# A change to a kernel

A Trainium2 kernel in raw Bass. Each change is traced through the code before it is run; then its result is given, and at the end why.

## The inputs

From the reference program:

~~~python
kernel_name = 'mk_adaln_ffn_d1_seqx_r8_42eab4'
~~~

The reference program's inputs, by name, type and shape:

~~~text
x: float32 [64, 32, 512]
cond_128: float32 [64, 128]
L0_cond_W0: float32 [128, 128]
L0_cond_b0: float32 [128]
L0_cond_W1: float32 [128, 128]
L0_cond_b1: float32 [128]
L0_cond_W2: float32 [128, 8]
L0_cond_b2: float32 [8]
L0_cond_weight: float32 [8, 32, 32, 1]
L0_cond_bias_k: float32 [8, 32]
L0_ffn_gate_w: float32 [512, 8]
L0_ffn_up_w: float32 [512, 1024]
L0_ffn_down_w: float32 [1024, 512]
L0_ffn_fc1_w: float32 [512, 256]
L0_ffn_fc2_w: float32 [256, 512]
L0_ffn_expert_w: float32 [256, 256]
L0_ffn_ln_gamma: float32 [512]
L0_ffn_ln_beta: float32 [512]
~~~

## The kernel

This version passes the check below. Parts that the changes do not touch are left out, as marked.

~~~python
import concourse.bass as bass
from concourse import mybir
from contextlib import ExitStack
def adaln_ffn_kernel(
    nc: bass.Bass,
    x: bass.AP,
    mlp: bass.AP,
    kernels: bass.AP,
    latents: bass.AP,
    experts: bass.AP,
    up_w: bass.AP,
    down_w: bass.AP,
    affine: bass.AP,
    out: bass.AP,
):
    fp32 = mybir.dt.float32
    f32r = mybir.dt.float32r
    ALU = mybir.AluOpType
    ACT = mybir.ActivationFunctionType
    AX = mybir.AxisListType
    NB, C, HID = x.shape
    D = mlp.shape[0]
    K = mlp.shape[1] - NB - 2 * D - 2
    LO, K2 = slice(0, K), 2 * K
    ONE_BITS = 0x3F800000
    INT = up_w.shape[1]
    LAT = experts.shape[0]
    NE = latents.shape[1] - LAT
    P = 128
    G = P // C
    NT = NB // G
    TB = 4
    TOK = TB * P
    NBLK = NT // TB
    HC, IC, LC = HID // P, INT // P, LAT // P
    FIRST, REST = slice(0, LAT + HID // 2), slice(LAT + HID // 2, LAT + HID)
    EPS = 1e-5
    WB = 4
    UP_COLS = [(0, 1), (1, 1), (2, 2), (4, 2), (6, 2)]
    DNC = IC // 4
    UP_BANK = [m % WB for m in range(IC)]
    LAT_BANK = [0, 1]
    GATE_BANK = 2
    MIX_BANK = [3, 5, 7, 0]
    MIX0_BANK = [2, 3, 4, 5]
    x_v = x.rearrange("(n g) c h -> (g c) n h", g=G)
    out_v = out.rearrange("(n g) c h -> (g c) n h", g=G)
    up_v = up_w.rearrange("(k p) n -> p k n", p=P)
# ... lines 49 to 52 left out
    aggb_dram = nc.dram_tensor("aggb_dram", (NB * C,), fp32).ap()
    ctx = ExitStack()
    with ctx:
        def sb(name, shape, dt=fp32):
            return ctx.enter_context(nc.sbuf_tensor(name, shape, dt))
        def sem(name):
            return ctx.enter_context(nc.semaphore(name))
# ... lines 60 to 72 left out
        lat_lo = sb("lat_lo", [P, LC, TOK], f32r)
        x_cur = sb("x_cur", [P, TB, HID])
        h_full = sb("h_full", [P, 2, TOK])
        relu_sq = sb("relu_sq", [P, 2, TOK])
# ... lines 77 to 120 left out
        att_tiles = sb("att_tiles", [P, NT, K])
        att_P = sb("att_P", [P, NT, K])
        hid1 = sb("hid1", [D, NB])
        hid2 = sb("hid2", [D, NB])
# ... lines 125 to 144 left out
        ps = ctx.enter_context(nc.psum_tensor("ps", [P, 8, TOK], fp32))
        H1 = ps[:, 4, 0:2 * NB].rearrange("p (a b) -> p a b", a=2)
        H2 = ps[:, 4, 2 * NB:4 * NB].rearrange("p (a b) -> p a b", a=2)
        LOGIT = ps[0:NB, 2, 0:K]
        ATT_T = ps[0:K2, 4, 256:256 + NB]
        ATT_P = ps[:, 1, 0:NT * K].rearrange("p (t k) -> p t k", k=K)
        WEIGHT_T = ps[:, 5, 0:K * C]
        IDLE = ps[:, 0, 0:2 * P].rearrange("p (a n) -> p a n", a=2)
        GATE = ps[:, GATE_BANK, 0:P].rearrange("p (t r) -> p t r", t=TB)
        FIRST_BIAS = ps[:, 1, :]
        AGGB_ROWS = ps[0:NB, 0, 2 * P:2 * P + C]
        Q = [ps[:, 6, :], ps[:, 7, :]]
        SPREAD = ps[:, 3, 0:P]
        LAST = slice((TB - 1) * P, TB * P)
        lat_scaled = relu_sq[:, :, 0:P]
        def shared(t):
            return ps[:, 4 + t % 2, :]
        def routed(t):
            return ps[:, 6 + t % 2, :]
        def last_shared(half):
            return [shared(TB - 1), ps[:, LAT_BANK[0], :]][half][:, 0:HID // 2]
        mlp_loaded = [sem(f"mlp_loaded{i}") for i in range(2)]
        weight_loaded = sem("weight_loaded")
        bias_loaded = sem("bias_loaded")
        experts_loaded = [sem(f"experts_loaded{i}") for i in range(LC + 1)]
        b2_loaded = sem("b2_loaded")
        x_loaded = sem("x_loaded")
        first_x_loaded = sem("first_x_loaded")
        up_loaded = [sem(f"up_loaded{i}") for i in range(len(UP_COLS))]
        latents_loaded = sem("latents_loaded")
        down_loaded = [sem(f"down_loaded{i}") for i in range(4)]
        affine_loaded = sem("affine_loaded")
        stored = [sem(f"stored{t}") for t in range(TB)]
        zeroed = sem("zeroed")
        const_ready = sem("const_ready")
        dve_const = sem("dve_const")
        warmed = sem("warmed")
        h1_done = sem("h1_done")
        gelu_done = sem("gelu_done")
        h2_done = sem("h2_done")
        logit_done = sem("logit_done")
        max_done = sem("max_done")
        exp_done = sem("exp_done")
        inv_done = sem("inv_done")
        att_done = sem("att_done")
        attT_done = sem("attT_done")
        attT_copied = sem("attT_copied")
        sel_g_ready = sem("sel_g_ready")
        sel_ready = sem("sel_ready")
        weight_t_ready = sem("weight_t_ready")
        repeat_ready = sem("repeat_ready")
        padded = sem("padded")
        logit_ready = sem("logit_ready")
        weightT_done = sem("weightT_done")
        weightT_copied = sem("weightT_copied")
        att_tiles_ready = sem("att_tiles_ready")
        attP_done = sem("attP_done")
        attP_copied = sem("attP_copied")
        first_terms_ready = sem("first_terms_ready")
        first_agg_ready = sem("first_agg_ready")
        next_terms_ready = sem("next_terms_ready")
        next_agg_ready = sem("next_agg_ready")
        q_done = sem("q_done")
        q_hi_ready = sem("q_hi_ready")
        q_lo_ready = sem("q_lo_ready")
        attb_ready = sem("attb_ready")
        attb_hi_ready = [sem(f"attb_hi_ready{i}") for i in range(2)]
        attb_lo_ready = sem("attb_lo_ready")
        rows_done = sem("rows_done")
        rows_copied = sem("rows_copied")
        rows_stored = sem("rows_stored")
        aggb_loaded = sem("aggb_loaded")
        mix0_act = sem("mix0_act")
        mix0_dve = sem("mix0_dve")
        mix0_pool = sem("mix0_pool")
        up_hi_ready = sem("up_hi_ready")
        up_lo_ready = sem("up_lo_ready")
        fc1_hi_ready = sem("fc1_hi_ready")
        fc1_lo_ready = sem("fc1_lo_ready")
        down_hi_ready = sem("down_hi_ready")
        down_lo_ready = sem("down_lo_ready")
        mix_ready = sem("mix_ready")
        mix_done = sem("mix_done")
        h_ready = sem("h_ready")
        h_kept = sem("h_kept")
        bias_spread = sem("bias_spread")
        bias_copied = sem("bias_copied")
        h_hi_ready = sem("h_hi_ready")
        h_lo_ready = sem("h_lo_ready")
        up_done = sem("up_done")
        relu_done = sem("relu_done")
        square_done = sem("square_done")
        sq_hi_ready = sem("sq_hi_ready")
        sq_lo_ready = sem("sq_lo_ready")
        lat_done = sem("lat_done")
        lat_hi_ready = sem("lat_hi_ready")
        lat_lo_ready = sem("lat_lo_ready")
        gate_done = sem("gate_done")
        gate_copied = sem("gate_copied")
        gate_turned = sem("gate_turned")
        top8_done = sem("top8_done")
        top2_done = sem("top2_done")
        routed_done = sem("routed_done")
        scaled_done = sem("scaled_done")
        shared_done = sem("shared_done")
        y_done = sem("y_done")
        spread_done = sem("spread_done")
        spread_copied = sem("spread_copied")
        lat_scaled_ready = sem("lat_scaled_ready")
        last_hi_ready = sem("last_hi_ready")
        last_lo_ready = sem("last_lo_ready")
        stats_done = sem("stats_done")
        eps_added = sem("eps_added")
        mv_done = sem("mv_done")
        rstd_done = sem("rstd_done")
        gamma_done = sem("gamma_done")
        final_done = sem("final_done")
        xbeta_ready = sem("xbeta_ready")
        def wait_past(eng, semaphore, value):
            if not (isinstance(value, int) and value == 0):
                eng.wait_ge(semaphore, value)
        block = ctx.enter_context(nc.Block())
        @block.sync
        def _(sp):
            sp.dma_start(mlp_sb[:, 0:NB + D], mlp[:, 0:NB + D]).then_inc(mlp_loaded[0], 16)
            sp.dma_start(b2_rows[:, :], kernels[0, C * C + C:C * C + C + K].partition_broadcast(NB)
                         ).then_inc(b2_loaded, 16)
            for m in range(LC):
                sp.dma_start(experts_sb[:, m, FIRST], experts_v[:, m, FIRST]).then_inc(experts_loaded[m], 16)
            sp.dma_start(experts_sb[:, :, REST], experts_v[:, :, REST]).then_inc(experts_loaded[LC], 16)
            sp.dma_start(x_cur[:, 0:2, :], x_v[:, 0:2, :]).then_inc(first_x_loaded, 16)
            sp.dma_start(x_cur[:, 2:TB, :], x_v[:, 2:TB, :]).then_inc(x_loaded, 16)
            for i, (m, n) in enumerate(UP_COLS):
                cols = slice(m * P, (m + n) * P)
                sp.dma_start(up_raw[:, :, cols], up_v[:, :, cols]).then_inc(up_loaded[i], 16)
            sp.wait_ge(rows_copied, 1)
            sp.dma_start(aggb_dram.rearrange("(b o) -> b o", o=C), aggb_rows[:, :]).then_inc(rows_stored, 16)
            sp.dma_start(latents_sb[:, :, :], latents_v).then_inc(latents_loaded, 16)
            sp.dma_start(affine_sb[:, :, :], affine.partition_broadcast(P)).then_inc(affine_loaded, 16)
            sp.wait_ge(rows_stored, 16)
            sp.dma_start(agg_b[:, TOK:], aggb_dram[TOK:].partition_broadcast(P)).then_inc(aggb_loaded, 16)
            sp.wait_ge(up_hi_ready, IC)
            sp.wait_ge(up_lo_ready, IC)
            for i in range(4):
                sp.dma_start(down_raw[:, i * DNC:(i + 1) * DNC, :],
                             down_v[:, i * DNC:(i + 1) * DNC, :]).then_inc(down_loaded[i], 16)
            def load_next_x(b):
                sp.wait_ge(mix_done, HC * (b + 1))
                sp.wait_ge(xbeta_ready, b + 1)
                sp.dma_start(x_cur[:, :, :], x_v[:, bass.ds((b + 1) * TB, TB), :]).then_inc(x_loaded, 16)
            def store_block(b, tiles=TB):
                for t in range(tiles):
                    sp.wait_ge(final_done, TB * b + t + 1)
                    sp.dma_start(out_v[:, bass.ds(b * TB + t, 1), :],
                                 out_buf[:, t:t + 1, :]).then_inc(stored[t], 16)
            with sp.Fori(0, NBLK - 1) as b:
                load_next_x(b)
                store_block(b)
            store_block(NBLK - 1, TB - 1)
            for half in (0, 1):
                cols = slice(half * HID // 2, (half + 1) * HID // 2)
                sp.wait_ge(final_done, NT + half)
                sp.dma_start(out_v[:, NT - 1:NT, cols], out_buf[:, TB - 1:TB, cols]).then_inc(stored[TB - 1], 16)
            for t in range(TB - 1):
                sp.wait_ge(stored[t], 16 * NBLK)
            sp.wait_ge(stored[TB - 1], 16 * (NBLK + 1))
        @block.gpsimd
        def _(pool):
            nc.gpsimd.memset(ident[:, :], 0.0).then_inc(zeroed, 1)
            pool.wait_ge(zeroed, 1)
            nc.gpsimd.affine_select(out=ident[:, :], in_=ident[:, :], compare_op=ALU.not_equal, fill=1.0,
                                    base=0, pattern=[[-1, P]], channel_multiplier=1).then_inc(const_ready, 1)
            nc.gpsimd.memset(mix[:, :, :], 0.0).then_inc(const_ready, 1)
            nc.gpsimd.memset(half[:, :], -0.5).then_inc(const_ready, 1)
            nc.gpsimd.memset(bias_rows.bitcast(mybir.dt.uint32), 0).then_inc(const_ready, 1)
            pool.wait_ge(bias_loaded, 16)
            pool.wait_ge(attT_copied, 1)
            for part in (0, 1):
                cols = slice(part * TOK // 2, (part + 1) * TOK // 2)
                seqs = slice(part * TOK // C // 2, (part + 1) * TOK // C // 2)
                nc.gpsimd.tensor_tensor(
                    att_bias[:, cols].rearrange("k (b o) -> k b o", o=C),
                    att_T[:, seqs].unsqueeze(2).to_broadcast([K2, TOK // C // 2, C]),
                    bias_raw.unsqueeze(1).to_broadcast([K2, TOK // C // 2, C]),
                    ALU.mult).then_inc(attb_ready, 1)
            pool.wait_ge(const_ready, 4)
            pool.wait_ge(attb_ready, 2)
            pool.wait_ge(first_agg_ready, 1)
            r = slice((G - 1) * C, G * C)
            nc.gpsimd.tensor_copy(mix[r, 0:2, r], agg[r, 0:2, :]).then_inc(mix0_pool, 1)
            pool.wait_ge(mix0_pool, 1)
            for part in (0, 1):
                cols = slice(part * TOK // 2, (part + 1) * TOK // 2)
                pool.wait_ge(attb_hi_ready[part], 1)
                nc.gpsimd.tensor_tensor(bias_parts[LO, cols], att_bias[LO, cols], bias_parts[LO, cols].bitcast(fp32),
                                        ALU.subtract).then_inc(attb_lo_ready, 1)
            def next_mix(b):
                pool.wait_ge(mix_done, HC * (b + 1))
                pool.wait_ge(xbeta_ready, b + 1)
                pool.wait_ge(next_agg_ready, b + 1)
                for g in range(G):
                    if g > 0:
                        pool.wait_ge(mix_ready, G * b + g)
                    r = slice(g * C, (g + 1) * C)
                    nc.gpsimd.tensor_copy(mix[r, :, r], agg[r, bass.ds((b + 1) * TB, TB), :]).then_inc(mix_ready, 1)
            def x_plus_beta(b):
                pool.wait_ge(x_loaded, 16 * (b + 1))
                pool.wait_ge(final_done, TB * b)
                nc.gpsimd.tensor_tensor(x_beta, x_cur[:, :, :],
                                        beta_b.unsqueeze(1).to_broadcast([P, TB, HID]),
                                        ALU.add).then_inc(xbeta_ready, 1)
            def inverse_deviations(b):
                for t in range(TB):
                    pool.wait_ge(mv_done, 2 * (TB * b + t + 1))
                    nc.gpsimd.tensor_tensor(rstd[:, :], mv[:, 1:2], half[:, :], ALU.pow).then_inc(rstd_done, 1)
            pool.wait_ge(affine_loaded, 16)
            next_mix(0)
            pool.wait_ge(mix_ready, G)
            inverse_deviations(0)
            with pool.Fori(1, NBLK - 1) as b:
                x_plus_beta(b)
                next_mix(b)
                pool.wait_ge(mix_ready, G * (b + 1))
                inverse_deviations(b)
            x_plus_beta(NBLK - 1)
            inverse_deviations(NBLK - 1)
        @block.scalar
        def _(act):
            act.dma_start(weight_raw[:, :, :], weight_v).then_inc(weight_loaded, 16)
            act.dma_start(mlp_sb[:, NB + D:], mlp[:, NB + D:]).then_inc(mlp_loaded[1], 16)
            act.dma_start(bias_sb[:, :], kernels[0:K2, C * C:]).then_inc(bias_loaded, 16)
            act.wait_ge(dve_const, 2)
            nc.scalar.activation(warm[:, :], warm[:, :], ACT.Gelu).then_inc(warmed, 1)
            act.wait_ge(mlp_loaded[1], 16)
            act.wait_ge(h1_done, 1)
            nc.scalar.activation(hid1[:, :], H1[:, 0, :], ACT.Gelu, bias=b0_sb).then_inc(gelu_done, 1)
            act.wait_ge(h2_done, 1)
            nc.scalar.activation(hid2[:, :], H2[:, 0, :], ACT.Gelu, bias=b1_sb).then_inc(gelu_done, 1)
            act.wait_ge(warmed, 1)
            nc.scalar.activation(warm[:, :], warm[:, :], ACT.Exp).then_inc(warmed, 1)
            act.wait_ge(logit_ready, 1)
            act.wait_ge(max_done, 1)
            nc.scalar.activation(att_exp[:, :], logit_sb[:, :], ACT.Exp, bias=neg_max[:, :],
                                 accum_out=exp_sum[:, :]).then_inc(exp_done, 1)
            act.wait_ge(inv_done, 1)
            nc.scalar.mul(att[:, :, :], att_exp[:, :].unsqueeze(1).to_broadcast([NB, 2, K]),
                          exp_inv[:, 0:1]).then_inc(att_done, 1)
            act.wait_ge(attT_done, 1)
            nc.scalar.copy(att_T[:, :], ATT_T).then_inc(attT_copied, 1)
            def split_up(i):
                m, n = UP_COLS[i]
                cols = slice(m * P, (m + n) * P)
                act.wait_ge(up_loaded[i], 16)
                nc.scalar.copy(up_hi[:, :, cols], up_raw[:, :, cols]).then_inc(up_hi_ready, n)
            def q_high(lc):
                act.wait_ge(q_done, lc + 1)
                nc.scalar.copy(q_hi[:, lc, :], Q[lc]).then_inc(q_hi_ready, 1)
            def mix_high(b):
                for c in range(HC):
                    act.wait_ge(h_ready, HC * (b - 1) + c + 1)
                    nc.scalar.copy(h_hi[:, c, :], h_sum[c]).then_inc(h_hi_ready, 1)
            def first_mix_high(c):
                act.wait_ge(h_kept, c + 1)
                nc.scalar.copy(h_hi[:, c, :], h_sum[c]).then_inc(h_hi_ready, 1)
            def bias_high(part):
                cols = slice(part * TOK // 2, (part + 1) * TOK // 2)
                act.wait_ge(attb_ready, part + 1)
                nc.scalar.copy(bias_parts[:, cols], att_bias[:, cols]).then_inc(attb_hi_ready[part], 1)
            def first_mix_tiles(pair):
                act.wait_ge(first_agg_ready, pair + 1)
                for g in ((0, 1, 2), (0, 1))[pair]:
                    r = slice(g * C, (g + 1) * C)
                    ts = slice(2 * pair, 2 * pair + 2)
                    nc.scalar.copy(mix[r, ts, r], agg[r, ts, :]).then_inc(mix0_act, 1)
            act.wait_ge(const_ready, 4)
            bias_high(0)
            first_mix_tiles(0)
            bias_high(1)
            first_mix_tiles(1)
            act.wait_ge(first_terms_ready, 2)
            nc.scalar.copy(att_P[:, :, :], ATT_P).then_inc(attP_copied, 1)
            split_up(0)
            act.wait_ge(bias_spread, 1)
            nc.scalar.copy(agg_b[:, 0:TOK], FIRST_BIAS).then_inc(bias_copied, 1)
            act.wait_ge(rows_done, 1)
            nc.scalar.copy(aggb_rows[:, :], AGGB_ROWS).then_inc(rows_copied, 1)
            split_up(1)
            for c in range(HC):
                first_mix_high(c)
            for i in range(2, len(UP_COLS)):
                split_up(i)
            act.wait_ge(latents_loaded, 16)
            nc.scalar.copy(fc1_hi[:, :, :], fc1_raw).then_inc(fc1_hi_ready, 1)
            def relu_square(b, m):
                act.wait_ge(up_done, IC * b + m + 1)
                wait_past(act, sq_lo_ready, IC * b + max(m - 1, 0))
                nc.scalar.activation(relu_sq[:, m % 2, :], ps[:, UP_BANK[m], :], ACT.Relu).then_inc(relu_done, 1)
                act.wait_ge(relu_done, IC * b + m + 1)
                nc.scalar.activation(relu_sq[:, m % 2, :], relu_sq[:, m % 2, :], ACT.Square).then_inc(square_done, 1)
            def latent_gate(b):
                for lc in range(LC):
                    act.wait_ge(lat_done, LC * b + lc + 1)
                    nc.scalar.copy(lat_hi[:, lc, :], ps[:, LAT_BANK[lc], :]).then_inc(lat_hi_ready, 1)
                act.wait_ge(gate_done, G * (b + 1))
                nc.scalar.copy(gate_rows[:, :, :], GATE).then_inc(gate_copied, 1)
            def scale_routed(b, tiles=TB):
                act.wait_ge(top2_done, b + 1)
                for t in range(tiles):
                    act.wait_ge(routed_done, TB * b + t + 1)
                    wait_past(act, final_done, TB * b + max(t - 1, 0))
                    nc.scalar.mul(y_buf[:, t % 2, :], routed(t), top2[:, t:t + 1]).then_inc(scaled_done, 1)
            def down_high(i):
                ks = slice(i * DNC, (i + 1) * DNC)
                act.wait_ge(down_loaded[i], 16)
                nc.scalar.copy(down_hi[:, ks, :], down_raw[:, ks, :]).then_inc(down_hi_ready, 1)
            for m in range(IC):
                relu_square(0, m)
                if m == 3:
                    down_high(0)
                    down_high(1)
                if m in (4, 5):
                    down_high(m - 2)
                if m in (6, 7):
                    q_high(m - 6)
            latent_gate(0)
            mix_high(1)
            scale_routed(0)
            with act.Fori(1, NBLK - 1) as b:
                for m in range(IC):
                    relu_square(b, m)
                latent_gate(b)
                mix_high(b + 1)
                scale_routed(b)
            for m in range(IC):
                relu_square(NBLK - 1, m)
            latent_gate(NBLK - 1)
            act.wait_ge(gate_turned, NBLK)
            act.wait_ge(spread_done, 1)
            nc.scalar.copy(spread_sb, SPREAD).then_inc(spread_copied, 1)
            for lc in range(LC):
                act.wait_ge(lat_scaled_ready, lc + 1)
                nc.scalar.copy(lat_hi[:, lc, LAST], lat_scaled[:, lc, :]).then_inc(last_hi_ready, 1)
            scale_routed(NBLK - 1, TB - 1)
        @block.vector
        def _(dve):
            nc.vector.memset(idle[:, :].bitcast(mybir.dt.uint32), ONE_BITS).then_inc(dve_const, 1)
            nc.vector.memset(warm[:, :], 0.0).then_inc(dve_const, 1)
            nc.vector.memset(weight_pad, 0.0).then_inc(padded, 1)
            nc.vector.memset(repeat[:, :, :], 0.0).then_inc(padded, 1)
            nc.vector.memset(ones[:, :].bitcast(mybir.dt.uint32), ONE_BITS).then_inc(dve_const, 1)
            dve.wait_ge(const_ready, 1)
            nc.vector.tensor_reduce(sel_g[:, :], ident[0:NB, 0:NB].rearrange("b (t g) -> b g t", g=G), AX.X,
                                    ALU.add).then_inc(sel_g_ready, 1)
            nc.vector.tensor_reduce(in_tile[:, :], ident[0:NB, 0:NB].rearrange("b (t g) -> b t g", g=G), AX.X,
                                    ALU.add).then_inc(sel_g_ready, 1)
            dve.wait_ge(sel_g_ready, 1)
            nc.vector.tensor_copy(sel[0:NB, :, :], sel_g[:, :].unsqueeze(2).to_broadcast([NB, G, C])).then_inc(sel_ready, 1)
            dve.wait_ge(padded, 2)
            nc.vector.tensor_copy(repeat[0:C, :, :], ident[0:C, 0:C].unsqueeze(1).to_broadcast([C, G, C])
                                  ).then_inc(repeat_ready, 1)
            nc.vector.memset(sel[NB:P, :, :], 0.0).then_inc(padded, 1)
            nc.vector.memset(att_tiles[NB:P, :, :], 0.0).then_inc(padded, 1)
            dve.wait_ge(weight_loaded, 16)
            nc.vector.transpose(weight_t[:, :, :].rearrange("i k o -> i (k o)"),
                                weight_raw[:, :, :].rearrange("o k i -> o (k i)")).then_inc(weight_t_ready, 1)
            dve.wait_ge(logit_done, 1)
            dve.wait_ge(b2_loaded, 16)
            nc.vector.tensor_tensor(logit_sb[:, :], LOGIT, b2_rows[:, :], ALU.add).then_inc(logit_ready, 1)
            dve.wait_ge(logit_ready, 1)
            nc.vector.tensor_reduce(neg_max[:, :], logit_sb[:, :], AX.X, ALU.max, negate=True).then_inc(max_done, 1)
            dve.wait_ge(exp_done, 1)
            nc.vector.reciprocal(exp_inv[:, :], exp_sum[:, :]).then_inc(inv_done, 1)
            dve.wait_ge(inv_done, 1)
            dve.wait_ge(sel_g_ready, 2)
            nc.vector.scalar_tensor_tensor(
                out=att_tiles[0:NB, :, :], in0=att_exp[:, :].unsqueeze(1).to_broadcast([NB, NT, K]),
                scalar=exp_inv[:, 0:1], in1=in_tile[:, :].unsqueeze(2).to_broadcast([NB, NT, K]),
                op0=ALU.mult, op1=ALU.mult).then_inc(att_tiles_ready, 1)
            dve.wait_ge(weightT_done, 1)
            nc.vector.tensor_copy(weight_T[:, :, :], WEIGHT_T.rearrange("p (k o) -> p o k", o=C)
                                  ).then_inc(weightT_copied, 1)
            dve.wait_ge(weightT_copied, 1)
            dve.wait_ge(attP_done, 1)
            for pair in (0, 1):
                ts = slice(2 * pair, 2 * pair + 2)
                nc.vector.tensor_tensor(
                    first_terms[:, ts, :, :], weight_T[:, :, :].unsqueeze(1).to_broadcast([P, 2, C, K]),
                    ATT_P[:, ts, :].unsqueeze(2).to_broadcast([P, 2, C, K]), ALU.mult).then_inc(first_terms_ready, 1)
                dve.wait_ge(first_terms_ready, pair + 1)
                nc.vector.tensor_reduce(agg[:, ts, :], first_terms[:, ts, :, :], AX.X, ALU.add
                                        ).then_inc(first_agg_ready, 1)
            def split_up(m, n=1):
                cols = slice(m * P, (m + n) * P)
                dve.wait_ge(up_hi_ready, m + n)
                nc.vector.tensor_tensor(up_lo[:, :, cols], up_raw[:, :, cols],
                                        up_hi[:, :, cols].bitcast(fp32), ALU.subtract).then_inc(up_lo_ready, n)
            def q_low(lc):
                dve.wait_ge(q_hi_ready, lc + 1)
                nc.vector.tensor_tensor(q_lo[:, lc, :], Q[lc], q_hi[:, lc, :].bitcast(fp32),
                                        ALU.subtract).then_inc(q_lo_ready, 1)
            def mix_bias(b, c):
                dve.wait_ge(mix_done, HC * b + c + 1)
                nc.vector.tensor_tensor(h_sum[c], ps[:, MIX_BANK[c], :],
                                        agg_b[:, bass.ds(b * TOK, TOK)], ALU.add).then_inc(h_ready, 1)
            def first_mix_bias(c):
                if c >= 2:
                    dve.wait_ge(q_done, LC)
                dve.wait_ge(mix_done, c + 1)
                nc.vector.tensor_tensor(h_sum[c], ps[:, MIX0_BANK[c], :], agg_b[:, 0:TOK], ALU.add).then_inc(h_kept, 1)
            def first_mix_low(c):
                dve.wait_ge(h_hi_ready, c + 1)
                nc.vector.tensor_tensor(h_lo[:, c, :], h_sum[c], h_hi[:, c, :].bitcast(fp32),
                                        ALU.subtract).then_inc(h_lo_ready, 1)
            def spread_aggregate(b):
                if isinstance(b, int) and b == 0:
                    dve.wait_ge(attP_copied, 1)
                    dve.wait_ge(mix0_act, 5)
                else:
                    dve.wait_ge(mix_ready, G * b)
                nc.vector.tensor_tensor(
                    next_terms, weight_T[:, :, :].unsqueeze(1).to_broadcast([P, TB, C, K]),
                    att_P[:, bass.ds((b + 1) * TB, TB), :].unsqueeze(2).to_broadcast([P, TB, C, K]),
                    ALU.mult).then_inc(next_terms_ready, 1)
            def sum_aggregate(b):
                dve.wait_ge(next_terms_ready, b + 1)
                nc.vector.tensor_reduce(agg[:, bass.ds((b + 1) * TB, TB), :], next_terms, AX.X, ALU.add).then_inc(next_agg_ready, 1)
            def mix_low(b, c):
                dve.wait_ge(h_hi_ready, HC * b + c + 1)
                nc.vector.tensor_tensor(h_lo[:, c, :], h_sum[c], h_hi[:, c, :].bitcast(fp32),
                                        ALU.subtract).then_inc(h_lo_ready, 1)
# ... lines 575 to 593 left out
            def split_square(b, m):
                dve.wait_ge(square_done, IC * b + m + 1)
                nc.vector.tensor_copy(sq_hi[:, m, :], relu_sq[:, m % 2, :]).then_inc(sq_hi_ready, 1)
                dve.wait_ge(sq_hi_ready, IC * b + m + 1)
                nc.vector.tensor_tensor(sq_lo[:, m, :], relu_sq[:, m % 2, :], sq_hi[:, m, :].bitcast(fp32),
                                        ALU.subtract).then_inc(sq_lo_ready, 1)
            def latent_low(b):
                for lc in range(LC):
                    dve.wait_ge(lat_hi_ready, LC * b + lc + 1)
                    nc.vector.tensor_tensor(lat_lo[:, lc, :], ps[:, LAT_BANK[lc], :],
                                            lat_hi[:, lc, :].bitcast(fp32), ALU.subtract).then_inc(lat_lo_ready, 1)
            def top_two(b):
                dve.wait_ge(gate_copied, b + 1)
                nc.vector.transpose(logits[:, :, :].rearrange("p t e -> p (t e)"),
                                    gate_rows[:, :, :].rearrange("p t r -> p (t r)")).then_inc(gate_turned, 1)
                dve.wait_ge(latents_loaded, 16)
                dve.wait_ge(gate_turned, b + 1)
                for t in range(TB):
                    nc.vector.max(out=top8[:, t, :], in_=logits[:, t, 0:NE]).then_inc(top8_done, 1)
                dve.wait_ge(top8_done, TB * (b + 1))
                nc.vector.tensor_tensor(top2[:, :], top8[:, :, 0], top8[:, :, 1], ALU.add).then_inc(top2_done, 1)
# ... lines 615 to 664 left out
            def down_low(i):
                ks = slice(i * DNC, (i + 1) * DNC)
                dve.wait_ge(down_hi_ready, i + 1)
                nc.vector.tensor_tensor(down_lo[:, ks, :], down_raw[:, ks, :], down_hi[:, ks, :].bitcast(fp32),
                                        ALU.subtract).then_inc(down_lo_ready, 1)
            def fc1_low():
                dve.wait_ge(fc1_hi_ready, 1)
                nc.vector.tensor_tensor(fc1_lo[:, :, :], fc1_raw, fc1_hi[:, :, :].bitcast(fp32),
                                        ALU.subtract).then_inc(fc1_lo_ready, 1)
            def first_x_plus_beta():
                dve.wait_ge(affine_loaded, 16)
                dve.wait_ge(first_x_loaded, 16)
                dve.wait_ge(x_loaded, 16)
                dve.wait_ge(down_hi_ready, 2)
                dve.wait_ge(down_lo_ready, 2)
                nc.vector.tensor_tensor(x_beta, x_cur[:, :, :], beta_b.unsqueeze(1).to_broadcast([P, TB, HID]),
                                        ALU.add).then_inc(xbeta_ready, 1)
            split_square(0, 0)
# ... lines 683 to 699 left out
            latent_low(0)
            dve.wait_ge(aggb_loaded, 16)
            mix_bias(1, 0)
            mix_bias(1, 1)
            top_two(0)
            mix_low(1, 0)
            mix_bias(1, 2)
            mix_low(1, 1)
            mix_bias(1, 3)
            mix_low(1, 2)
            mix_low(1, 3)
            for t in range(TB):
                normalise(0, t)
            with dve.Fori(1, NBLK - 1) as b:
                for m in range(IC):
                    split_square(b, m)
                    if m == 3:
                        spread_aggregate(b)
                    if m == 4:
                        sum_aggregate(b)
                latent_low(b)
                mix_bias(b + 1, 0)
                mix_bias(b + 1, 1)
                top_two(b)
                mix_low(b + 1, 0)
                mix_bias(b + 1, 2)
                mix_low(b + 1, 1)
                mix_bias(b + 1, 3)
                mix_low(b + 1, 2)
                mix_low(b + 1, 3)
                for t in range(TB):
                    normalise(b, t)
            for m in range(IC):
                split_square(NBLK - 1, m)
            latent_low(NBLK - 1)
            top_two(NBLK - 1)
            dve.wait_ge(spread_copied, 1)
            for lc in range(LC):
                nc.vector.tensor_tensor(lat_scaled[:, lc, :], ps[:, LAT_BANK[lc], LAST], spread_sb,
                                        ALU.mult).then_inc(lat_scaled_ready, 1)
            for lc in range(LC):
                dve.wait_ge(last_hi_ready, lc + 1)
                nc.vector.tensor_tensor(lat_lo[:, lc, LAST], lat_scaled[:, lc, :], lat_hi[:, lc, LAST].bitcast(fp32),
                                        ALU.subtract).then_inc(last_lo_ready, 1)
            for t in range(TB - 1):
                normalise(NBLK - 1, t)
            normalise_last()
        @block.tensor
        def _(pe):
            def stay_warm(n):
                for i in range(n):
                    nc.tensor.matmul(IDLE, idle[:, :], idle[:, :].unsqueeze(1).to_broadcast([P, 2, P]),
                                     start=True, stop=True)
            def fold_expert(lc, half, m):
                cols = slice(half * HID // 2, (half + 1) * HID // 2)
                return nc.tensor.matmul(Q[lc][:, cols], expert_T[:, m, lc * P:(lc + 1) * P],
                                        fc2_raw[:, m, cols], start=(m == 0), stop=(m == LC - 1))
            pe.wait_ge(dve_const, 1)
            stay_warm(9)
            pe.wait_ge(const_ready, 1)
            pe.wait_ge(mlp_loaded[0], 16)
            nc.tensor.matmul(H1, w0_sb, cond_T.unsqueeze(1).to_broadcast([D, 2, NB]),
                             start=True, stop=True).then_inc(h1_done, 1)
            stay_warm(4)
            pe.wait_ge(dve_const, 3)
            pe.wait_ge(sel_ready, 1)
            pe.wait_ge(padded, 4)
            pe.wait_ge(repeat_ready, 1)
            pe.wait_ge(mlp_loaded[1], 16)
            pe.wait_ge(gelu_done, 1)
            nc.tensor.matmul(H2, w1_sb, hid1[:, :].unsqueeze(1).to_broadcast([D, 2, NB]),
                             start=True, stop=True).then_inc(h2_done, 1)
            pe.wait_ge(weight_t_ready, 1)
            nc.tensor.matmul(WEIGHT_T, repeat[:, :, :].rearrange("j g i -> j (g i)"), weight_pad,
                             start=True, stop=True).then_inc(weightT_done, 1)
            pe.wait_ge(gelu_done, 2)
            nc.tensor.matmul(LOGIT, hid2[:, :], w2_sb, start=True, stop=True).then_inc(logit_done, 1)
            pe.wait_ge(experts_loaded[0], 16)
            fold_expert(0, 0, 0)
            fold_expert(1, 0, 0)
            pe.wait_ge(experts_loaded[1], 16)
            fold_expert(0, 0, 1)
            fold_expert(1, 0, 1)
            pe.wait_ge(att_tiles_ready, 1)
            nc.tensor.matmul(ATT_P.rearrange("p t k -> p (t k)"), sel[:, :, :].rearrange("b g i -> b (g i)"),
                             att_tiles[:, :, :].rearrange("b t k -> b (t k)"),
                             start=True, stop=True).then_inc(attP_done, 1)
            pe.wait_ge(att_done, 1)
            nc.tensor.transpose(ATT_T, att[:, :, :].rearrange("b a k -> b (a k)"),
                                ident[0:NB, 0:NB]).then_inc(attT_done, 1)
            pe.wait_ge(experts_loaded[LC], 16)
            fold_expert(0, 1, 0)
            fold_expert(0, 1, 1).then_inc(q_done, 1)
            fold_expert(1, 1, 0)
            fold_expert(1, 1, 1).then_inc(q_done, 1)
            pe.wait_ge(bias_loaded, 16)
            pe.wait_ge(attT_copied, 1)
            nc.tensor.matmul(AGGB_ROWS, att_T[0:K, :], bias_raw[0:K, :], start=True, stop=True).then_inc(rows_done, 1)
            def mix_chunk(b, c, bank):
                for t in range(TB):
                    last = nc.tensor.matmul(ps[:, bank, t * P:(t + 1) * P],
                                            x_cur[:, t, c * P:(c + 1) * P], mix[:, t, :], start=True, stop=True)
                last.then_inc(mix_done, 1)
            def first_mix_tiles(c, tiles):
                for t in tiles:
                    last = nc.tensor.matmul(ps[:, MIX0_BANK[c], t * P:(t + 1) * P], x_cur[:, t, c * P:(c + 1) * P],
                                            mix[:, t, :], start=True, stop=True)
                return last
            pe.wait_ge(first_x_loaded, 16)
            pe.wait_ge(mix0_pool, 1)
            pe.wait_ge(mix0_act, 3)
            for c in range(HC - 1):
                first_mix_tiles(c, (0, 1))
            pe.wait_ge(attb_lo_ready, 2)
            pe.wait_ge(attP_copied, 1)
            nc.tensor.matmul(FIRST_BIAS, ones[:, :], bias_rows, start=True, stop=True).then_inc(bias_spread, 1)
            first_mix_tiles(HC - 1, (0, 1))
            pe.wait_ge(x_loaded, 16)
            pe.wait_ge(mix0_act, 5)
            pe.wait_ge(mix0_dve, 2)
            for c in range(HC):
                first_mix_tiles(c, (2, 3)).then_inc(mix_done, 1)
            def three_products(dst, a_hi, a_lo, b_hi, b_lo, first, last):
                nc.tensor.matmul(dst, a_hi, b_hi, start=first, stop=False)
                nc.tensor.matmul(dst, a_hi, b_lo, start=False, stop=False)
                return nc.tensor.matmul(dst, a_lo, b_hi, start=False, stop=last)
            def up_chunk(m, c):
                cols = slice(m * P, (m + 1) * P)
                return three_products(ps[:, UP_BANK[m], :], up_hi[:, c, cols], up_lo[:, c, cols],
                                      h_hi[:, c, :], h_lo[:, c, :], c == 0, c == HC - 1)
            def up_first_block():
                pe.wait_ge(rows_copied, 1)
                pe.wait_ge(bias_copied, 1)
                for c in range(HC):
                    pe.wait_ge(h_hi_ready, c + 1)
                    for m in (0, 1):
                        cols = slice(m * P, (m + 1) * P)
                        pe.wait_ge(up_lo_ready, m + 1)
                        nc.tensor.matmul(ps[:, UP_BANK[m], :], up_hi[:, c, cols], h_hi[:, c, :],
                                         start=(c == 0), stop=False)
                        nc.tensor.matmul(ps[:, UP_BANK[m], :], up_lo[:, c, cols], h_hi[:, c, :],
                                         start=False, stop=False)
                    pe.wait_ge(h_lo_ready, c + 1)
                    for m in (0, 1):
                        last = nc.tensor.matmul(ps[:, UP_BANK[m], :], up_hi[:, c, m * P:(m + 1) * P], h_lo[:, c, :],
                                                start=False, stop=(c == HC - 1))
                        if c == HC - 1:
                            last.then_inc(up_done, 1)
                for m in range(2, IC):
                    pe.wait_ge(up_lo_ready, m + 1)
                    if m < WB:
                        pe.wait_ge(h_kept, m - 1)
                    else:
                        pe.wait_ge(relu_done, m - WB + 1)
                    for c in range(HC):
                        last = up_chunk(m, c)
                    last.then_inc(up_done, 1)
            def up_product(b):
                for m in range(IC):
                    if m >= WB:
                        pe.wait_ge(relu_done, IC * b + m - WB + 1)
                    for c in range(HC):
                        if m == 0:
                            pe.wait_ge(h_hi_ready, HC * b + c + 1)
                            pe.wait_ge(h_lo_ready, HC * b + c + 1)
                        last = up_chunk(m, c)
                    last.then_inc(up_done, 1)
            def latent_product(b):
                for lc in range(LC):
                    cols = slice(lc * P, (lc + 1) * P)
                    pe.wait_ge(relu_done, IC * b + WB + lc + 1)
                    for c in range(HC):
                        last = three_products(ps[:, LAT_BANK[lc], :], fc1_hi[:, c, cols], fc1_lo[:, c, cols],
                                              h_hi[:, c, :], h_lo[:, c, :], c == 0, c == HC - 1)
                    last.then_inc(lat_done, 1)
            def gate_product(b):
                pe.wait_ge(relu_done, IC * b + WB + LC + 1)
                pe.wait_ge(h_kept, HC)
                last = [None] * G
                for c in range(HC):
                    tokens = h_sum[c].rearrange("p (t q r) -> p q t r", q=G, r=C)
                    for q in range(G):
                        last[q] = nc.tensor.matmul(ps[q * C:q * C + NE, GATE_BANK, 0:P], gate_raw[:, c, :],
                                                   tokens[:, q, :, :], start=(c == 0), stop=(c == HC - 1),
                                                   tile_position=(0, q * C))
                for q in range(G):
                    last[q].then_inc(gate_done, 1)
            def down_product(b, first_block=False, last_block=False):
                for t in range(TB):
                    rows = slice(t * P, (t + 1) * P)
                    wait_past(pe, y_done, TB * b + max(t - 1, 0))
                    if t == 1 and not last_block:
                        pe.wait_ge(h_ready, HC * b + 3)
                    if last_block and t == TB - 1:
                        pe.wait_ge(last_lo_ready, LC)
                        for half in (0, 1):
                            cols = slice(half * HID // 2, (half + 1) * HID // 2)
                            for lc in range(LC):
                                three_products(last_shared(half), lat_hi[:, lc, rows], lat_lo[:, lc, rows],
                                               q_hi[:, lc, cols], q_lo[:, lc, cols], lc == 0, False)
                            for m in range(IC):
                                last = three_products(last_shared(half), sq_hi[:, m, rows], sq_lo[:, m, rows],
                                                      down_hi[:, m, cols], down_lo[:, m, cols],
                                                      False, m == IC - 1)
                            last.then_inc(shared_done, 1)
                        continue
                    for lc in range(LC):
                        if t == 0:
                            pe.wait_ge(lat_hi_ready, LC * b + lc + 1)
                            pe.wait_ge(lat_lo_ready, LC * b + lc + 1)
                        last = three_products(routed(t), lat_hi[:, lc, rows], lat_lo[:, lc, rows],
                                              q_hi[:, lc, :], q_lo[:, lc, :], lc == 0, lc == LC - 1)
                    last.then_inc(routed_done, 1)
                    for m in range(IC):
                        if t == 0:
                            if first_block and m % DNC == 0:
                                pe.wait_ge(down_lo_ready, m // DNC + 1)
                            pe.wait_ge(sq_lo_ready, IC * b + m + 1)
                        last = three_products(shared(t), sq_hi[:, m, rows], sq_lo[:, m, rows],
                                              down_hi[:, m, :], down_lo[:, m, :], m == 0, m == IC - 1)
                    last.then_inc(shared_done, 1)
                    if last_block and t == 0:
                        pe.wait_ge(top2_done, NBLK)
                        nc.tensor.matmul(SPREAD, top2[:, TB - 1:TB].to_broadcast([P, P]), ident[:, :],
                                         start=True, stop=True).then_inc(spread_done, 1)
            def block_of(b, first_block=False, last_block=False):
                if first_block:
                    up_first_block()
                    pe.wait_ge(fc1_lo_ready, 1)
                else:
                    up_product(b)
                latent_product(b)
                gate_product(b)
                if not last_block:
                    pe.wait_ge(x_loaded, 16 * (b + 2))
                    pe.wait_ge(mix_ready, G * (b + 1))
                    pe.wait_ge(relu_done, IC * (b + 1))
# ... lines 937 to 952 left out
_OUTS = [((64, 32, 512), 'float32')]
def kernel(x, cond_128, L0_cond_W0, L0_cond_b0, L0_cond_W1, L0_cond_b1, L0_cond_W2, L0_cond_b2, L0_cond_weight,
# ... lines 955 to 982 left out
    for name, value in ins.items():
        v = _np.ascontiguousarray(value)
        arrays[f"in_{name}_dram"] = v
        args.append(nc.dram_tensor(f"in_{name}_dram", v.shape, _mybir.dt.from_np(v.dtype), kind="ExternalInput").ap())
    for i, (shape, dtype) in enumerate(_OUTS):
        dt = _mybir.dt.from_np(_np.dtype(dtype))
        args.append(nc.dram_tensor(f"out_{i}_dram", shape, dt, kind="ExternalOutput").ap())
# ... lines 990 to 994 left out
~~~

## The check

Each version is built for the chip and then run in the instruction-level simulator with its race detector on. The run must end, and the outputs must be finite and agree with the reference within bounds. A version can fail by a data race, a semaphore race, a deadlock, NaN or inf, wrong values, a read of memory that it has not written, or a refusal by the build. The simulator fills memory that was never written with NaN and refuses most reads of bytes that still belong to an earlier tile.

## Change 1, to the kernel above

~~~diff
--- before.py
+++ after.py
@@ -391,6 +391,8 @@
                           exp_inv[:, 0:1]).then_inc(att_done, 1)
             act.wait_ge(attT_done, 1)
             nc.scalar.copy(att_T[:, :], ATT_T).then_inc(attT_copied, 1)
+            act.wait_ge(attP_done, 1)
+            nc.scalar.copy(att_P[:, :, :], ATT_P).then_inc(attP_copied, 1)
             def split_up(i):
                 m, n = UP_COLS[i]
                 cols = slice(m * P, (m + n) * P)
@@ -421,8 +423,6 @@
             first_mix_tiles(0)
             bias_high(1)
             first_mix_tiles(1)
-            act.wait_ge(first_terms_ready, 2)
-            nc.scalar.copy(att_P[:, :, :], ATT_P).then_inc(attP_copied, 1)
             split_up(0)
             act.wait_ge(bias_spread, 1)
             nc.scalar.copy(agg_b[:, 0:TOK], FIRST_BIAS).then_inc(bias_copied, 1)
@@ -812,6 +812,7 @@
                 first_mix_tiles(c, (0, 1))
             pe.wait_ge(attb_lo_ready, 2)
             pe.wait_ge(attP_copied, 1)
+            pe.wait_ge(first_terms_ready, 2)
             nc.tensor.matmul(FIRST_BIAS, ones[:, :], bias_rows, start=True, stop=True).then_inc(bias_spread, 1)
             first_mix_tiles(HC - 1, (0, 1))
             pe.wait_ge(x_loaded, 16)
~~~

### Trace

1. Hunks, in order.
- Hunk 1 (ScalarE): adds `act.wait_ge(attP_done, 1)` and the copy `att_P <- ATT_P` with `then_inc(attP_copied, 1)`, straight after the `att_T` copy. Touches PSUM bank 1, columns 0:NT*K, SBUF `att_P`, `attP_done`, `attP_copied`.
- Hunk 2 (ScalarE): removes the same copy from after `first_mix_tiles(1)`, and with it `act.wait_ge(first_terms_ready, 2)`.
- Hunk 3 (TensorE): adds `pe.wait_ge(first_terms_ready, 2)` before the `FIRST_BIAS` matmul into bank 1.

2. Numbers. The output is (64, 32, 512), so NB=64, C=32, G=4, NT=16, TB=4, NBLK=4. `ATT_P = ps[:, 1, 0:NT * K]` covers bank 1 on all 128 partitions, all four quadrants. `FIRST_BIAS = ps[:, 1, :]` is the same bank.

3. Is `ATT_P` written before the moved read? TensorE writes it in the `sel` × `att_tiles` matmul with `.then_inc(attP_done, 1)`, the only increment of that semaphore. `act.wait_ge(attP_done, 1)` stands directly before the copy, so the read follows the write. A PSUM fp32 source and an SBUF destination are legal on ScalarE.

4. Can the new waits block for ever? `attP_done` needs `att_tiles_ready`, which VectorE raises after `inv_done`; that needs `exp_done`, raised earlier in ScalarE's stream. No cycle there. `first_terms_ready` reaches 2 after `weightT_copied`, `attP_done` and VectorE's own first product; none depends on `FIRST_BIAS`. Both counts are reachable, and each value comes from one fixed increment.

5. Does `FIRST_BIAS` overwrite bank 1 too early? Its readers are ScalarE's copy and VectorE's two products. Before the change `attP_copied` implied `first_terms_ready >= 2`, through the removed wait. Now `pe.wait_ge(attP_copied, 1)` covers the copy and the added `pe.wait_ge(first_terms_ready, 2)` covers both products. The write-after-read is closed by those two lines.

6. Other users of `attP_copied` and `att_P`. `spread_aggregate(0)` has `dve.wait_ge(attP_copied, 1)` before it reads `att_P`, and the copy is still the one writer. Its call sits in left-out lines; the printed wait suffices. TensorE's `first_mix_tiles(HC - 1, (0, 1))` writes `MIX0_BANK[3]` = bank 5, where `WEIGHT_T` lives. VectorE's copy out of bank 5 precedes the products through `dve.wait_ge(weightT_copied, 1)`, so hunk 3's wait still orders that write.

7. What followed the removed wait on ScalarE? `first_mix_tiles(1)` already holds `act.wait_ge(first_agg_ready, pair + 1)` = 2, and the second increment comes from the reduce behind `dve.wait_ge(first_terms_ready, pair + 1)` = 2. `split_up(0)` and all later ScalarE work therefore stay behind both products.

8. Neighbours of the moved copy. Before it, the `att_T` copy reads bank 4 and writes another tensor. After it come `const_ready`, `bias_high(0)` and the `mix` copies, all in SBUF and none on `att_P`. Nothing conflicts on ScalarE itself.

9. Who else is in bank 1 while the moved copy runs? VectorE passes `dve.wait_ge(weightT_copied, 1)` and `dve.wait_ge(attP_done, 1)`, then loops:
- pair 0: `tensor_tensor` reads `ATT_P[:, 0:2, :]`, columns 0:2K, `first_terms_ready` becomes 1; the reduce makes `first_agg_ready` 1.
- pair 1: reads `ATT_P[:, 2:4, :]`, columns 2K:4K, `first_terms_ready` becomes 2.

ScalarE's copy reads columns 0:16K of that bank on the same 128 partitions.

10. Does anything put the copy before the products? VectorE's waits up to the loop trace back on ScalarE only to `exp_done`. Its wait on `attP_copied` is inside `spread_aggregate`, after the loop. No order in this direction.

11. Does anything put the products before the copy? ScalarE's waits up to it are `inv_done`, `attT_done` and `attP_done`. `attT_done` comes from the transpose behind `pe.wait_ge(att_done, 1)`; TensorE's latest wait on VectorE at that point is `att_tiles_ready`, raised before the products. The only printed line that kept the copy behind them by name was the removed wait, and the copy has also left its place behind `first_agg_ready >= 2`. The two engines are unordered on bank 1.

12. Is a read beside a read harmful? The Trainium skill, "PSUM — Partial Sum Buffer", states that two different engines on one bank × quadrant at once raise a collision error, ScalarE read with VectorE read included, on the same or disjoint columns. Overlap in time is plausible too: the short transpose follows the `ATT_P` matmul, the `att_T` copy follows it, and VectorE is then in its two products.

13. Left out in part: `block_of`, `kernel`, `normalise`, `normalise_last`; none of them decides steps 9 to 12.

14. Weighing. Write-before-read on `ATT_P`, the `FIRST_BIAS` overwrite and the liveness of the new waits all close on quoted lines. One fault stays: ScalarE's copy and VectorE's `first_terms` products read PSUM bank 1 with no order either way, on every schedule. The doubt is only that both accesses are reads. The forecast is a PSUM bank conflict, reported as a data race in the prologue.

Verdict before the run: it fails with a data race (chance of passing: 14 in 100).

### Result

The version failed with a data race.

~~~text
PsumBankConflict: PSUM bank conflict (core 0): Activation READ(ps) and the earlier DVE READ(ps) both use PSUM bank 1, partitions 0-31, and nothing orders them: the earlier instruction is DVE instruction #18 and engine Activation is only synchronized with DVE instructions through #16.
Prior Instruction I-614 : DVE TensorTensor wait:S[attP_done]>=1 out=[dt.float32@relu_sq_set:[[1024, 128], [1, 512]]] in=[dt.float32@weight_T_set:[[256, 128], [0, 2], [1, 256]], dt.float32@ps_set+512:[[4096, 128], [8, 2], [0, 32], [1, 8]]] op=AluOpType.mult  update:S[first_terms_ready]++1
Current Instruction I-295 : ACT TensorCopy wait:S[attP_done]>=1 out=[dt.float32@att_P_set:[[128, 128], [1, 128]]] in=[dt.float32@ps_set+512:[[4096, 128], [1, 128]]]  update:S[attP_copied]++1
~~~

## Trying a fix

Steps 9 to 12 found it: I-295 is the moved `att_P` copy and I-614 (DVE #18) the pair 0 product, both reading bank 1; ScalarE is synchronized only through #16. VectorE must wait for `attP_copied`, which keeps the copy early and orders both products.

~~~diff
--- before.py
+++ after.py
@@ -526,4 +526,5 @@
             dve.wait_ge(weightT_copied, 1)
             dve.wait_ge(attP_done, 1)
+            dve.wait_ge(attP_copied, 1)
             for pair in (0, 1):
                 ts = slice(2 * pair, 2 * pair + 2)
~~~

The copy raises `attP_copied` on completion, so both VectorE reads of bank 1 follow it. The added wait risks a deadlock, but the copy needs only `inv_done`, `attT_done` and `attP_done`, all reachable before the products. `first_terms_ready` at 2 still guards `FIRST_BIAS`, and `first_agg_ready` at 2 still holds later ScalarE work back. Left-out code that relied on the old order is the remaining doubt. Chance of passing: 93 in 100.

The patched version passed the check.

The run confirms that `dve.wait_ge(attP_copied, 1)` cures the fault; the patched version was not run on a chip. It makes VectorE's products wait for the `att_P` copy, which they did not do in the passing kernel. The forecast's "the copy needs only" three waits is false: ScalarE also passes `logit_ready` and `max_done`, among others, all reachable. Waiting for `first_terms_ready` before the moved copy would also order the reads, but put it after the products.

## Why change 1 failed

The rule is in the Trainium skill, "PSUM — Partial Sum Buffer": two engines may not use one bank × quadrant at once, read against read included. In the passing kernel the copy stood behind `act.wait_ge(first_terms_ready, 2)` and the `first_agg_ready` wait for 2. By that page a chip is harmed when the reads overlap in time: status 1004 and mostly wrong read data. Whether they overlap there is not run.

The trace in hindsight. Steps 10 to 12 hold and decided it: step 11 in one direction, step 10 in the other, step 12 with the rule. Step 11 names just the last three ScalarE waits; the earlier ones on VectorE (`dve_const`, `logit_ready`, `max_done`) lie before instruction 16. The message settles step 14's doubt: a read beside a read is reported. Steps 6 and 10 rested on the left-out call of `spread_aggregate(0)`. The failing run could not show the closures in steps 4 to 7 past its stop; the patched version, which keeps all three hunks of the change, ran to the end with no second fault.

To carry over. When a ScalarE read of PSUM is moved earlier, list every other engine that touches the same bank and quadrants, VectorE reads included, and find a wait that orders each pair. Handing the removed wait to the later writer of the bank does not order the two readers.
